# A change to a kernel

A Trainium2 kernel in raw Bass. Each change is traced through the code before it is run; then its result is given, and at the end why.

## The inputs

The reference program's inputs, by name, type and shape:

~~~text
x: float32 [4, 256, 256]
fside_BxS2xS2_0: float32 [4, 256, 256]
ctx_1024: float32 [4, 256, 128]
L0_attn_Wq: float32 [256, 256]
L0_attn_Wk: float32 [256, 256]
L0_attn_Wv: float32 [256, 256]
L0_attn_Wo: float32 [256, 256]
L0_ffn_w_gate: float32 [256, 1024]
L0_ffn_w_up: float32 [256, 1024]
L0_ffn_w_down: float32 [1024, 256]
L1_attn_norm_w: float32 [256]
L1_attn_W_skip: float32 [512, 256]
L1_attn_W_in: float32 [512, 256]
L1_attn_conv_w: float32 [512, 1, 4]
L1_attn_conv_b: float32 [512]
L1_attn_W_d1: float32 [128, 512]
L1_attn_W_d2: float32 [512, 128]
L1_attn_b_d2: float32 [512]
L1_attn_W_Bm: float32 [16, 512]
L1_attn_W_Cm: float32 [16, 512]
L1_attn_A_log: float32 [512, 16]
L1_attn_W_D: float32 [512]
L1_attn_W_out: float32 [256, 512]
L1_xattn_Wq: float32 [128, 128]
L1_xattn_bq: float32 [128]
L1_xattn_Wk: float32 [128, 128]
L1_xattn_bk: float32 [128]
L1_ffn_router_weight: float32 [32, 256]
L1_ffn_w_gate: float32 [32, 256, 96]
L1_ffn_w_up: float32 [32, 256, 96]
L1_ffn_w_down: float32 [32, 96, 256]
L1_ffn_sw_gate: float32 [256, 512]
L1_ffn_sw_up: float32 [256, 512]
L1_ffn_sw_down: float32 [512, 256]
L1_ffn_sgate_w: float32 [256, 1]
~~~

## The kernel

This version passes the check below. Parts that the changes do not touch are left out, as marked.

~~~python
from contextlib import ExitStack, contextmanager
import numpy as np
import concourse.bass as bass
from concourse import mybir
F32 = mybir.dt.float32
BF16 = mybir.dt.bfloat16
F32R = mybir.dt.float32r
ALU = mybir.AluOpType
ACT = mybir.ActivationFunctionType
AX = mybir.AxisListType
P = 128
B, S, D = 4, 256, 256
# ... lines 13 to 19 left out
EI, NS, R, KC = 512, 16, 128, 4
KE = EI // P
# ... lines 22 to 24 left out
HALF = T // 2
# ... lines 26 to 32 left out
NQ = 4
# ... lines 34 to 42 left out
    def credit(self, eng, passes=1):
        eng.sem_inc(self.sem, passes * self.per)
    def now(self, eng, i, k, lane=0):
        eng.wait_ge(self.sem, (i + 1) * self.per + lane * self.steps + k + 1)
    def before(self, eng, i, k, lane=0):
# ... lines 48 to 52 left out
def buffers(ctx, nc):
    def sb(name, shape, dt=F32):
        return ctx.enter_context(nc.sbuf_tensor(name, shape, dt))
    def ps(name, banks=1):
        return ctx.enter_context(nc.psum_tensor(name, [P, 512 * banks], F32))
# ... lines 58 to 72 left out
class Norm:
    def __init__(self, ctx, nc):
# ... lines 75 to 84 left out
        self.half = sb("plus_half", [P, B * TT])
# ... lines 86 to 109 left out
    def scaled(self, eng, r, b):
        eng.wait_ge(self.rstd_ready, r * B + b + 1)
        for t in range(TT * b, TT * (b + 1)):
            eng.tensor_scalar(self.XN[:, b, t % TT, :], self.X[:, b, t % TT, :],
                              self.mv[:, t, 0:1], self.rstd[:, t:t + 1],
                              ALU.subtract, ALU.mult).then_inc(self.xn_ready, 1)
    def vector(self, eng, r, beside=None):
# ... lines 117 to 122 left out
    def rstd_of(self, eng, r, b):
        at = slice(TT * b, TT * (b + 1))
# ... lines 125 to 128 left out
    def gpsimd(self, eng, r, whole=False):
# ... lines 130 to 146 left out
    def tensor(self, eng, r, banks, src=None, ready=None, per=1):
# ... lines 148 to 160 left out
    def scalar(self, eng, r, banks, scale=None, after=None):
# ... lines 162 to 173 left out
def split_product(eng, out, terms, start=True, stop=True):
# ... lines 175 to 178 left out
class SplitX:
# ... lines 180 to 183 left out
    def half(self, k, i):
        return tuple(x[:, k, i * HALF:(i + 1) * HALF] for x in (self.high, self.low))
    def scalar(self, eng, r, b):
        if b % 2:
            at = slice((b - 1) * S, (b + 1) * S)
# ... lines 189 to 194 left out
    def low_of(self, eng, b, bank=None):
        eng.wait_ge(self.high_ready, b + 1)
        at = slice(b * S, (b + 1) * S)
        whole = self.nm.xnT[:, :, at] if bank is None else bank[:, :].rearrange("p (k t) -> p k t", k=KD)
        eng.tensor_tensor(self.low[:, :, at], whole, self.high[:, :, at].bitcast(F32), ALU.subtract).then_inc(self.low_ready, 1)
    def vector(self, eng):
        for i in range(2):
            at = slice(i * HALF, (i + 1) * HALF)
# ... lines 203 to 219 left out
def load_weights(eng, w, dram):
    for name, (tile, sem) in w.items():
        eng.dma_start(tile[(slice(None),) * len(tile.shape)], dram[name]).then_inc(sem, 16)
def attention(nc, nm, w, split, dram, diag):
    with ExitStack() as ctx:
# ... lines 225 to 259 left out
        def widen_low(eng, name):
            high, low = wide[name]
            for k in range(KD):
                eng.wait_ge(w_high[name], k + 1)
                if name == "wq":
                    for r in range(2):
                        op = eng.scalar_tensor_tensor(twice(low, k)[:, :, r, :], once(name, k)[:, :, r, :], HD ** -0.5,
                                                      twice(high, k)[:, :, r, :].bitcast(F32), ALU.mult, ALU.subtract)
# ... lines 268 to 289 left out
        def _(eng):
            nm.sems.clear_stale(eng)
            eng.memset(nm.mhalf[:, :], -0.5).then_inc(nm.consts, 1)
            eng.memset(nm.half[:, :], 0.5).then_inc(nm.consts, 1)
# ... lines 294 to 322 left out
        def _(eng):
            def project(b, n):
                name, bank = ("wq", "wk")[n % 2], bank_of(b, n)
                for a in range(2):
                    at = slice((n // 2 * 2 + a) * P, (n // 2 * 2 + a + 1) * P)
# ... lines 328 to 337 left out
            def scores(step, pair):
# ... lines 339 to 342 left out
                for h in range(TT):
                    for part in (KH, KL):
                        for a in range(2):
                            at = slice(32 * (2 * pair + a), 32 * (2 * pair + a + 1))
# ... lines 347 to 358 left out
            def scoresT(step, pair):
# ... lines 360 to 363 left out
                for c in range(TT):
                    for n in range(3):
                        for a in range(2):
                            at = slice(32 * (2 * pair + a), 32 * (2 * pair + a + 1))
# ... lines 368 to 483 left out
        def _(eng):
# ... lines 485 to 488 left out
            def parts(b, n):
                i = 4 * b + n
                eng.wait_ge(high_r, i + 1)
                at = slice(n // 2 * 2, n // 2 * 2 + 2)
                bank = bank_of(b, n)[:, :].rearrange("p (a t) -> p a t", a=2)
                if n % 2 == 0:
                    tile = Q[:, b % 2, at, :]
                    eng.scalar_tensor_tensor(tile, tile.bitcast(F32), masks[:, 0:1], bank, ALU.mult, ALU.add).then_inc(part_r, 1)
# ... lines 497 to 507 left out
            def normalise(step):
# ... lines 509 to 517 left out
                for h in range(TT):
                    op = eng.tensor_tensor(
                        normed(b)[:, h, g * GH * HD:(g + 1) * GH * HD].rearrange("p (j c) -> p j c", j=GH),
                        view[:, h, :, 0:HD], rden[:, h, :, None].to_broadcast((P, GH, HD)), ALU.mult)
# ... lines 522 to 528 left out
            def weight_amax(b):
# ... lines 530 to 532 left out
                for at, channels in ((slice(0, 2), w["fsT"][0][:, b, :, :]), (slice(2, 3), w["ctxT"][0][:, b, :])):
# ... lines 534 to 577 left out
        def _(eng):
# ... lines 579 to 582 left out
            def keep_xnT(b, bank):
# ... lines 584 to 587 left out
                at = slice(b * S, (b + 1) * S)
# ... lines 589 to 658 left out
def quantised(nc, nm, w, dram):
    with ExitStack() as ctx:
# ... lines 661 to 695 left out
        def _(eng):
            nm.gpsimd(eng, 1)
            for l in lanes:
                rt_r.of(eng, l, 0)
                eng.tensor_tensor(root[:, l, :], ratio[:, l, :], nm.half[:, 0:2], ALU.pow).then_inc(root_r.sem, 1)
            for l in lanes:
                rt2_r.of(eng, l, 0)
                eng.tensor_tensor(root2[:, l, :], ratio2[:, l, :], nm.half[:, 0:1], ALU.pow).then_inc(root2_r.sem, 1)
# ... lines 704 to 812 left out
        def _(eng):
# ... lines 814 to 821 left out
            for l in lanes:
                amf_r.of(eng, l, 0)
                eng.tensor_tensor(ratio[:, l, :], amf[:, l, :], nm.recip_w[:, l, 0:2], ALU.mult).then_inc(rt_r.sem, 1)
# ... lines 825 to 829 left out
            for l in lanes:
# ... lines 831 to 835 left out
                eng.tensor_scalar(sc[:, l, :], ra[:, l, :], EPS_Q, 1.0 / QMAX, ALU.max, ALU.mult).then_inc(sc_r.sem, 1)
# ... lines 837 to 841 left out
            for l in lanes:
                xs_r.of(eng, l, 0)
                gu_r.of(eng, l, 0)
                eng.scalar_tensor_tensor(gd[:, l, :], K[l][1][:, 0:S], sc[:, l, 2:3], XS[:, l, :],
                                         ALU.mult, ALU.mult).then_inc(gd_r.sem, 1)
                eng.scalar_tensor_tensor(ud[:, l, :], K[l][1][:, S:2 * S], sc[:, l, 3:4], XS[:, l, :],
                                         ALU.mult, ALU.mult).then_inc(ud_r.sem, 1)
            for l in lanes:
                sg_r.of(eng, l, 0)
                ud_r.of(eng, l, 0)
                eng.tensor_tensor(aa[:, l, :], sg[:, l, :], ud[:, l, :], ALU.mult).then_inc(aa_r.sem, 1)
# ... lines 853 to 857 left out
                eng.tensor_tensor(ratio2[:, l, :], amf2[:, l, :], nm.recip_w[:, l, 2:3], ALU.mult).then_inc(rt2_r.sem, 1)
# ... lines 859 to 863 left out
            for l in lanes:
# ... lines 865 to 868 left out
                eng.tensor_scalar(sc2[:, l, :], ra2[:, l, :], EPS_Q, 1.0 / QMAX, ALU.max, ALU.mult).then_inc(sc2_r.sem, 1)
# ... lines 870 to 875 left out
            for l in lanes:
                yy_r.of(eng, l, 0)
                ws_r.of(eng, l, 0)
                for h in range(TT):
                    eng.scalar_tensor_tensor(yd[:, l, h, :], K[l][1][:, h * D:(h + 1) * D], sc2[:, l, h:h + 1], WS[:, l, :],
                                             ALU.mult, ALU.mult).then_inc(y_r.sem, 1)
# ... lines 882 to 885 left out
def sparse(nc, nm, w, dram):
    with ExitStack() as ctx:
# ... lines 888 to 890 left out
        C = sb("s_wins", [P, 6, HALF], BF16)
# ... lines 892 to 896 left out
        NB = 3
        GP, UP = [ps(f"s_gate{n}") for n in range(NB)], [ps(f"s_up{n}") for n in range(NB)]
        OUT = [ps(f"s_out{n}") for n in range(2)]
        NT, STEPS = HALF // P, 4
        g_ps, u_ps, sg_r, ab_r, h_r, c_r, w1_r, w2_r, hs_r, hh_r, hl_r, o_ps, x_added = (
            nm.sems.new(f"s_{n}") for n in ("gate_ps", "up_ps", "silu_r", "abs_r", "h_r", "wins_r", "sums1_r", "sums2_r",
# ... lines 903 to 916 left out
        def _(eng):
            nm.tensor(eng, 2, OUT)
            def gates(q, j):
                u, at = 4 * q + j, (4 * (q % 2) + j) * P
                if u >= NB:
                    eng.wait_ge(sg_r, u - NB + 1)
                    eng.wait_ge(h_r, u - NB + 1)
                for bank, name, c in ((GP[u % NB], "f_gate", g_ps), (UP[u % NB], "f_up", u_ps)):
                    split_product(eng, bank[:, :], [
                        (w[name + "_high"][:, k, at:at + P], w[name + "_low"][:, k, at:at + P],
                         *x.half(k, q // 2)) for k in range(KD)]).then_inc(c, 1)
            def downs(q):
                for j in range(4):
# ... lines 930 to 935 left out
                    for t in range(NT):
                        rows = slice(t * P, (t + 1) * P)
# ... lines 938 to 949 left out
        def _(eng):
# ... lines 951 to 957 left out
            for q in range(STEPS):
                for j in range(4):
                    u = 4 * q + j
                    eng.wait_ge(g_ps, u + 1)
                    if u >= 2:
                        eng.wait_ge(h_r, u - 1)
                    eng.activation(SG[:, u % 2, :], GP[u % NB][:, :], ACT.Silu).then_inc(sg_r, 1)
                    if q and j == 0:
                        highs(q - 1)
                    eng.wait_ge(h_r, u + 1)
# ... lines 968 to 972 left out
        def _(eng):
            nm.vector(eng, 2)
            x.vector(eng)
            def wins(q, a, b, n):
# ... lines 977 to 979 left out
                eng.tensor_tensor(C[:, n, :], A[:, a, :], A[:, b, :], ALU.is_ge).then_inc(c_r, 1)
# ... lines 981 to 990 left out
            for q in range(STEPS):
                for j in range(4):
# ... lines 993 to 997 left out
                    eng.tensor_tensor(H[:, j, :], SG[:, u % 2, :], UP[u % NB][:, :], ALU.mult).then_inc(h_r, 1)
# ... lines 999 to 1003 left out
                for j, (a, b) in enumerate(((0, 2), (5, 3), (2, 5), (4, 3))):
                    eng.tensor_tensor(W1[:, j, :], C[:, a, :], C[:, b, :], ALU.add).then_inc(w1_r, 1)
                for j, (a, b, op) in enumerate(((W1[:, 0, :], C[:, 4, :], ALU.add), (W1[:, 1, :], C[:, 0, :], ALU.subtract),
                                                (C[:, 1, :], W1[:, 2, :], ALU.subtract), (W1[:, 3, :], C[:, 1, :], ALU.add))):
                    eng.wait_ge(w1_r, 4 * q + j + 1)
                    eng.tensor_tensor(W2[:, j, :], a, b, op).then_inc(w2_r, 1)
                for j, (least, op) in enumerate(((2.0, ALU.is_ge), (1.0, ALU.is_ge), (0.0, ALU.is_ge), (1.0, ALU.is_le))):
# ... lines 1011 to 1013 left out
                    eng.scalar_tensor_tensor(HS[:, j, :], W2[:, j, :], least, H[:, j, :], op, ALU.mult).then_inc(hs_r, 1)
# ... lines 1015 to 1017 left out
def scan_inputs(nc, nm, w, dram, keep):
    with ExitStack() as ctx:
# ... lines 1020 to 1024 left out
        room = keep.M[:, 1, :, :, :].rearrange("p q k f -> p (q k f)").rearrange("p (a b k e) -> p a b k e", a=2, b=2, k=KD)
# ... lines 1026 to 1053 left out
        def half(t, e, i):
# ... lines 1055 to 1058 left out
        def _(eng):
            for i in range(2):
                bc_r.now(eng, i, 0)
                at = slice(i * HALF, (i + 1) * HALF)
                eng.dma_start(keep.c_dram[:, at], bc[NS:2 * NS, at]).then_inc(bc_out, 16)
                eng.wait_ge(bc_out, 16 * (i + 1))
                if i == 0:
                    for m in range(2):
                        keep.load_c(eng, m)
                    eng.wait_ge(keep.diag.zeroed, 16 * 2 * B)
                bt_r.now(eng, i, 1)
                for b in range(2 * i, 2 * i + 2):
                    keep.diag.write(eng, b, keep.bT)
                if i == 0:
                    eng.wait_ge(keep.diag.written, 16 * 4)
                    keep.load_m(eng, 0)
                    sk_ps.now(eng, 1, 3)
                    keep.load_m(eng, 1)
        @block.gpsimd
        def _(eng):
# ... lines 1079 to 1081 left out
            eng.tensor_tensor(sq[:, :], nm.rstd[:, :], nm.rstd[:, :], ALU.mult).then_inc(ms_ready, 1)
            eng.wait_ge(ms_ready, 1)
            eng.tensor_tensor(ss[:, :], sq[:, :], nm.mv[:, :, 1], ALU.mult).then_inc(ms_ready, 1)
# ... lines 1085 to 1093 left out
        def _(eng):
# ... lines 1095 to 1100 left out
            with eng.Fori(0, 2) as i:
                eng.wait_ge(x.low_ready, i + 1)
                for e in range(KE):
                    for bank, name, out_c, used in ((IN[e % 2], "m_in", in_ps, cin_r), (SK[e % 2], "m_skip", sk_ps, gt_r)):
                        (used.now(eng, i, e - 2) if e >= 2 else used.before(eng, i, e + 2))
                        cols = slice(e * P, (e + 1) * P)
                        split_product(eng, bank[:, :], [
                            (w_high[name][:, k, cols], w_low[name][:, k, cols], half(x.high, k, i), half(x.low, k, i))
                            for k in range(KD)]).then_inc(out_c.sem, 1)
            with eng.Fori(0, 2) as i:
                d1_r.before(eng, i, 0)
                for e in range(KE):
                    x2_r.now(eng, i, e)
                    mm = eng.matmul(D1[:, :], w["m_d1"][0][:, e, :], half(keep.x2, e, i), start=(e == 0), stop=(e == KE - 1))
                mm.then_inc(d1_ps.sem, 1)
                bt_r.before(eng, i, 1)
                for e in range(KE):
                    with fresh_addresses(nc):
                        mm = eng.matmul(BC[0:2 * NS, :], w["m_bc"][0][:, e, :], half(keep.x2, e, i), start=(e == 0),
# ... lines 1120 to 1139 left out
        def _(eng):
# ... lines 1141 to 1146 left out
            eng.activation(keep.A[:, :], a_log, ACT.Exp).then_inc(a_ready, 1)
            for e in range(KE):
                eng.activation(keep.skip[:, e, :], nm.ident[:, :], ACT.Copy, scale=w_d[:, e:e + 1])
            nm.scalar(eng, 3, D2, norm_w, after=x.scalar)
            nm.load_table(eng, ACT.Silu)
            with eng.Fori(0, 2) as i:
                for e in range(KE):
# ... lines 1154 to 1158 left out
                    eng.activation(half(keep.gate, e, i), SK[e % 2][:, :], ACT.Silu).then_inc(gt_r.sem, 1)
                    if e:
                        cv_r.now(eng, i, e - 1)
                        eng.activation(half(keep.x2, e - 1, i), cv[:, (e - 1) % 2, :, :].rearrange("p b t -> p (b t)"),
                                       ACT.Silu, bias=conv_b[:, e - 1:e]).then_inc(x2_r.sem, 1)
                cv_r.now(eng, i, KE - 1)
                eng.activation(half(keep.x2, KE - 1, i), cv[:, (KE - 1) % 2, :, :].rearrange("p b t -> p (b t)"),
                               ACT.Silu, bias=conv_b[:, KE - 1:KE]).then_inc(x2_r.sem, 1)
            with eng.Fori(0, 2) as i:
# ... lines 1168 to 1188 left out
                for n in range(2):
                    turned = BC[:, n * NBLK * NS:(n + 1) * NBLK * NS].rearrange("p (k q n) -> p q k n", k=NBLK, q=NQ)
                    with fresh_addresses(nc):
                        eng.activation(keep.bT[:, bass.ds(2 * i + n, 1), :, :, :].rearrange("p a q k n -> p (a q) k n"), turned,
                                       ACT.Copy).then_inc(bt_r.sem, 1)
        @block.vector
        def _(eng):
# ... lines 1196 to 1204 left out
            for t in range(NT):
                eng.wait_ge(nm.xn_ready, 3 * NT + t + 1)
                eng.tensor_scalar(XR[:, t // TT, t % TT, :], nm.XN[:, t // TT, t % TT, :], rms[:, t:t + 1], None,
                                  ALU.mult).then_inc(xr_ready, 1)
            low_weights(1, "m_skip")
            x.vector(eng)
            eng.wait_ge(padded, 1)
            eng.wait_ge(a_ready, 1)
            eng.tensor_scalar(keep.A[:, :], keep.A[:, :], -1.0, None, ALU.mult).then_inc(a_ready, 1)
            def relu_z(i, e):
                d2_ps.now(eng, i, e)
                az_r.now(eng, i, e)
                eng.tensor_scalar(half(keep.delta, e, i), D2[e % 2][:, :], b_d2[:, e:e + 1], 0.0, ALU.add, ALU.max)\
                   .then_inc(rz_r.sem, 1)
            def delta(i, e):
                lz_r.now(eng, i, e)
                rz_r.now(eng, i, e)
                eng.tensor_tensor(half(keep.delta, e, i), half(keep.delta, e, i), lz[:, e % 2, :], ALU.add).then_inc(dl_r.sem, 1)
            with eng.Fori(0, 2) as i:
                for e in range(KE):
                    cin_r.now(eng, i, e)
                    (x2_r.now(eng, i, e - 2) if e >= 2 else x2_r.before(eng, i, e + 2))
                    eng.tensor_scalar(cv[:, e % 2, :, :], cin[:, e % 2, :, 0:S], conv_w[:, e * KC:e * KC + 1], None,
                                      ALU.mult).then_inc(tap_r.sem, 1)
                    for q in range(1, KC):
                        tap_r.now(eng, i, 3 * e + q - 1)
                        eng.scalar_tensor_tensor(cv[:, e % 2, :, :], cin[:, e % 2, :, q:q + S],
                                                 conv_w[:, e * KC + q:e * KC + q + 1], cv[:, e % 2, :, :],
                                                 ALU.mult, ALU.add).then_inc((cv_r if q == KC - 1 else tap_r).sem, 1)
            with eng.Fori(0, 2) as i:
                bh_r.now(eng, i, 0)
                with fresh_addresses(nc):
                    eng.tensor_tensor(b_parts[:, :, 1, :], b_rows(i), b_parts[:, :, 0, :].bitcast(F32),
                                      ALU.subtract).then_inc(bl_r.sem, 1)
                for e in range(KE):
                    relu_z(i, e)
                for e in range(KE):
                    delta(i, e)
class Diagonals:
    def __init__(self, nc):
        self.dram = nc.dram_tensor("diag_scratch", (B, 2, TB * (ROW + NS // NQ)), F32, kind="Internal").ap()
        self.zeroed = nc.alloc_semaphore("m_diag_zeroed")
        self.written = nc.alloc_semaphore("m_diag_written")
    def region(self, b, g):
        return self.dram[b:b + 1, g:g + 1, :].rearrange("a c f -> (a c f)")
    def zero(self, eng, zeros):
        for b in range(B):
            for g in range(2):
                eng.dma_start(self.region(b, g).rearrange("(t f) -> t f", t=TB),
                              zeros.to_broadcast((TB, ROW + NS // NQ))).then_inc(self.zeroed, 16)
    def write(self, eng, b, bT):
        n = NS // NQ
        for g in range(2):
            places = self.region(b, g).rearrange("(t f) -> t f", t=TB)[:, 0:ROW].rearrange("t (c s) -> t c s", c=NQ * NBLK)
            eng.dma_start(places[:, :, 0:n], bT[g * TB:(g + 1) * TB, b, :, :, :].rearrange("p q k n -> p (q k) n"))\
               .then_inc(self.written, 16)
class Keep:
    def __init__(self, ctx, nc, w, diag):
        self.diag = diag
        sb, _ = buffers(ctx, nc)
        self.x2, self.gate = sb("m_x2T", [P, KE, T]), sb("m_gateT", [P, KE, T])
        self.delta = sb("m_deltaT", [P, KE, T])
        self.A = sb("m_A", [P, KE * NS])
        self.skip = sb("m_skip_diag", [P, KE, P])
        n = NS // NQ
        rows = sb("m_C", [P, 2, 2, n, S])
        third = w["m_wide"][0][:, :, :, :].rearrange("p a k e -> p (a k e)").rearrange("p (q n t) -> p q n t", q=2, n=n)
        self.C = [rows[:, 0, :, :, :], rows[:, 1, :, :, :], third]
        self.bT = sb("m_bT", [P, B, NQ, NBLK, n])
        self.c_in = [nc.alloc_semaphore(f"m_c_in{i}") for i in range(3)]
        self.M = sb("m_b_diag", [P, 2, NQ, NBLK, TB * n], F32R)
        self.m_in = [nc.alloc_semaphore(f"m_diag_in{i}") for i in range(2)]
        self.c_dram = nc.dram_tensor("c_scratch", (NS, T), F32, kind="Internal").ap()
    def load_c(self, eng, m):
        n, b, half = NS // NQ, m // 2, m % 2
        rows = self.c_dram[2 * half * n:2 * (half + 1) * n, b * S:(b + 1) * S].rearrange("(q n) t -> q n t", q=2)
        eng.dma_start(self.C[m % 3], rows[None, :, :, :].to_broadcast((P, 2, n, S))).then_inc(self.c_in[m % 3], 16)
    def load_m(self, eng, b):
        for g in range(2):
            rows = self.diag.region(b, g)[0:TB * ROW].rearrange("(t f) -> t f", f=ROW)
            eng.dma_start(self.M[g * TB:(g + 1) * TB, b % 2, :, :, :].rearrange("p q k f -> p (q k f)").bitcast(F32), rows)\
               .then_inc(self.m_in[b % 2], 16)
def scan(nc, nm, w, dram, keep):
    with ExitStack() as ctx:
# ... lines 1289 to 1295 stand in the diff
        ST = sb("m_dxT", [P, KE, NBLK, 2, P], F32R)
        room = nm.XN[:, :, :, :].rearrange("p b h f -> p (b h f)")
        dx = room[:, 0:2 * S].rearrange("p (r t) -> p r t", r=2)
        twice = room[:, 2 * S:6 * S].rearrange("p (r k g t) -> p r k g t", r=2, k=NBLK, g=2)
        yT = nm.xnT[:, :, :].rearrange("p r (e t) -> p r e t", e=KE)
        U = [ps(f"m_u{n}", 2) for n in range(2)]
        YA, YB, TP = [ps(f"m_y{n}") for n in range(2)], ps("m_y_crossed"), ps("m_dxT_ps")
        y_crossed = sb("m_y_crossed_sb", [P, 2, S])
        swap = sb("m_swap", [P, P])
        Y, O = ([bank[:, n * S:(n + 1) * S] for bank in YA] for n in range(2))
        LAST_O = [U[0][:, n * 2 * S:n * 2 * S + S] for n in range(TT)]
        sem = lambda n: nm.sems.new(n)
        dec_r, u_r, h_r, p_r, y_r = (sem(f"m_{n}_r") for n in ("decay", "u", "h", "p", "y"))
        dx_r, twice_r, high_r, low_r, tp_r = (sem(f"m_{n}") for n in ("dx_r", "dx_twice", "dxT_high", "dxT_low", "dxT_ps_r"))
        yT_r, o_r, x_r = (sem(f"m_{n}") for n in ("yT_r", "o_r", "x_r"))
        part_r, whole_r, swapped = (sem(f"m_{n}") for n in ("y_part_r", "y_whole_r", "y_swap_r"))
        block = ctx.enter_context(nc.Block())
        def at(k):
            return k // (KE * NQ), k // NQ % KE, k % NQ
        @block.sync
        def _(eng):
            keep.load_c(eng, 2)
            eng.wait_ge(keep.diag.written, 16 * 2 * B)
            for m in range(3, 2 * B):
                b, half = (m - 3) // 2, (m - 3) % 2
# ... lines 1321 to 1327 stand in the diff
            def repeat(p):
                eng.wait_ge(dx_r, p + 1)
                if p >= 2:
                    eng.wait_ge(tp_r, p - 1)
                eng.activation(twice[:, p % 2, :, :, :],
                               dx[:, p % 2, :].rearrange("p (k t) -> p k t", t=TB)[:, :, None, :].to_broadcast((P, NBLK, 2, TB)),
                               ACT.Copy).then_inc(twice_r, 1)
            def high(p):
                eng.wait_ge(tp_r, p + 1)
                if p >= KE:
                    eng.wait_ge(u_r, NQ * (p - KE) + NQ)
                eng.activation(ST[:, p % KE, :, 0, :], TP[:, :].rearrange("p (k e) -> p k e", k=NBLK), ACT.Copy).then_inc(high_r, 1)
            def decays(k):
                b, e, q = at(k)
                if k >= ND:
                    eng.wait_ge(h_r, k - ND + 1)
                for n in range(NN):
                    s = e * NS + q * NN + n
                    a = eng.activation(dec[:, k % ND, n, :], keep.delta[:, e, b * S:(b + 1) * S], ACT.Exp, scale=keep.A[:, s:s + 1])
                a.then_inc(dec_r, 1)
            def parts(slot):
                eng.wait_ge(y_r, NQ * slot + NQ)
                if slot >= 2:
                    eng.wait_ge(whole_r, slot - 1)
                eng.activation(y_crossed[:, slot % 2, :], YB[:, 0:S], ACT.Copy).then_inc(part_r, 1)
            for n in range(2):
                op = eng.activation(swap[:, n * P // 2:(n + 1) * P // 2], nm.ident[:, (1 - n) * P // 2:(2 - n) * P // 2], ACT.Copy)
            op.then_inc(swapped, 1)
            repeat(0)
            repeat(1)
            high(0)
            decays(0)
            repeat(2)
            high(1)
            decays(1)
            high(2)
            decays(2)
            for k in range(3, UNITS):
                slot, q = (k - 3) // NQ, (k - 3) % NQ
                if q == 0 and slot + AHEAD < SLOTS:
                    repeat(slot + AHEAD)
                if q == 2 and slot + AHEAD < SLOTS:
                    high(slot + AHEAD)
                decays(k)
                if k % NQ == 1 and k // NQ >= 2:
                    parts(k // NQ - 2)
            parts(SLOTS - 2)
            parts(SLOTS - 1)
        @block.gpsimd
        def _(eng):
            def product(p):
                b, e = p // KE, p % KE
                at_b = slice(b * S, (b + 1) * S)
                if p >= 2:
                    eng.wait_ge(twice_r, p - 1)
                eng.tensor_tensor(dx[:, p % 2, :], keep.delta[:, e, at_b], keep.x2[:, e, at_b], ALU.mult).then_inc(dx_r, 1)
            product(0)
# ... lines 1385 to 1398 stand in the diff
        @block.vector
        def _(eng):
            def low(p):
                eng.wait_ge(high_r, p + 1)
                eng.tensor_tensor(ST[:, p % KE, :, 1, :], TP[:, :].rearrange("p (k e) -> p k e", k=NBLK),
                                  ST[:, p % KE, :, 0, :].bitcast(F32), ALU.subtract).then_inc(low_r, 1)
            def gated(slot):
                b, e = slot // KE, slot % KE
                eng.wait_ge(whole_r, slot + 1)
                if e == 0 and b >= 2:
                    eng.wait_ge(o_r, TT * (b - 1))
                eng.tensor_tensor(yT[:, b % 2, e, :], Y[slot % 2], keep.gate[:, e, b * S:(b + 1) * S],
                                  ALU.mult).then_inc(yT_r, 1)
            def add(b, h):
                eng.wait_ge(o_r, TT * b + h + 1)
                o = O[(KE - 1 + h) % 2] if b < B - 1 else LAST_O[h]
                eng.tensor_tensor(nm.X[:, b, h, :], nm.X[:, b, h, :], o, ALU.add).then_inc(x_r, 1)
            def scans(k):
                b, e, q = at(k)
                eng.wait_ge(dec_r, k + 1)
                eng.wait_ge(u_r, k + 1)
                if k >= NB:
                    eng.wait_ge(y_r, k - NB + 1)
                inputs = U[k % 2][:, :].rearrange("p (t n) -> p n t", n=NN)
                for n in range(NN):
                    h = eng.tensor_tensor_scan(hb[:, k % NB, n, :], dec[:, k % ND, n, :], inputs[:, n, :], 0.0, ALU.mult, ALU.add)
                h.then_inc(h_r, 1)
            for p in range(AHEAD):
                low(p)
            for k in range(UNITS):
                slot, q = k // NQ, k % NQ
                scans(k)
                if q == 3 and slot + AHEAD < SLOTS:
                    low(slot + AHEAD)
                if q == 1 and slot >= 2:
                    gated(slot - 2)
                if q == 3 and slot > KE and slot % KE in (1, 2):
                    add(slot // KE - 1, slot % KE - 1)
            gated(SLOTS - 2)
            gated(SLOTS - 1)
            for b in range(B - 1):
                eng.wait_ge(x_r, TT * (b + 1))
                nm.statistics(eng, 4, b)
            for h in range(TT):
                add(B - 1, h)
            eng.wait_ge(x_r, TT * B)
            nm.statistics(eng, 4, B - 1)
        @block.tensor
        def _(eng):
            eng.wait_ge(w["m_out"][1], 16)
            def turn(p):
                eng.wait_ge(twice_r, p + 1)
                if p:
                    eng.wait_ge(low_r, p)
                for k in range(NBLK):
                    mm = eng.transpose(TP[:, k * P:(k + 1) * P], twice[:, p % 2, k, :, :].rearrange("p g t -> p (g t)"),
                                       nm.ident[:, :])
                mm.then_inc(tp_r, 1)
            def inputs(k):
                b, e, q = at(k)
                if k >= 2:
                    eng.wait_ge(h_r, k - 1)
                if q == 0:
                    eng.wait_ge(low_r, k // NQ + 1)
                if e == 0 and q == 0:
                    eng.wait_ge(keep.m_in[b % 2], 32 * (b // 2 + 1))
                for t in range(NBLK):
                    for a in range(2):
                        mm = eng.matmul(U[k % 2][:, t * TB * NN:(t + 1) * TB * NN], ST[:, e, t, a, :], M[:, b % 2, q, t, :],
                                        start=(a == 0), stop=(a == 1))
                mm.then_inc(u_r, 1)
            def skip(slot):
                b, e = slot // KE, slot % KE
                if slot >= 2:
                    eng.wait_ge(yT_r, slot - 1)
                if slot > KE and e in (1, 2):
                    eng.wait_ge(x_r, TT * (b - 1) + e)
                eng.matmul(Y[slot % 2], keep.skip[:, e, :], keep.x2[:, e, b * S:(b + 1) * S], start=True, stop=False,
                           skip_group_check=True)
            def sums(k):
# ... lines 1479 to 1485 stand in the diff
                        out = slice(64 * ((r + n) % 2), 64 * ((r + n) % 2 + 1))
                        bank = YB if n % 2 else YA[slot % 2]
                        mm = eng.matmul(bank[out, 0:S], nm.ident[rows, rows], hb[rows, k % NB, n, :],
                                        start=(q == 0 and n == 1), stop=(q == NQ - 1 and n == NN - 1), skip_group_check=True)
                mm.then_inc(y_r, 1)
            def whole(slot):
                eng.wait_ge(part_r, slot + 1)
                eng.matmul(Y[slot % 2], swap[:, :], y_crossed[:, slot % 2, :], start=False, stop=True,
                           skip_group_check=True).then_inc(whole_r, 1)
            def out_product(b, h, out, rows=range(KE)):
                eng.wait_ge(yT_r, min(KE * b + KE + h, SLOTS) if KE - 1 in rows else KE * b + KE - 1)
                for e in rows:
                    mm = eng.matmul(out, yT[:, b % 2, e, h * P:(h + 1) * P], w["m_out"][0][:, e, :],
                                    start=(e == 0), stop=(e == KE - 1))
                if KE - 1 in rows:
                    mm.then_inc(o_r, 1)
# ... lines 1502 to 1508 stand in the diff
                if LAG <= k < UNITS + LAG:
                    if (k - LAG) % NQ == 0:
                        skip((k - LAG) // NQ)
                    sums(k - LAG)
                if q == 1 and slot >= 2:
                    whole(slot - 2)
                if q == 2 and slot + AHEAD < SLOTS:
                    turn(slot + AHEAD)
                if q == 3 and KE < slot < SLOTS and slot % KE in (1, 2):
                    h = slot % KE - 1
                    out_product(slot // KE - 1, h, O[slot % 2])
            for h in range(TT):
                out_product(B - 1, h, LAST_O[h], range(KE - 1))
            for h in range(TT):
                out_product(B - 1, h, LAST_O[h], range(KE - 1, KE))
def selective_scan(nc, nm, w, dram, diag):
    with ExitStack() as ctx:
        keep = Keep(ctx, nc, w, diag)
        scan_inputs(nc, nm, w, dram, keep)
        nm.sems.next_phase()
        scan(nc, nm, w, dram, keep)
def context_attention(nc, nm, w, dram):
    with ExitStack() as ctx:
        sb, ps = buffers(ctx, nc)
        qkT = sb("c_qkT", [P, B, 2, S])
        nmax, sums, rs = sb("c_neg_max", [P, B, TT]), sb("c_sums", [P, B, TT]), sb("c_rsums", [P, B, TT])
        E, AN = sb("c_exp", [P, B, TT, S]), sb("c_probs", [P, B, TT, S])
        AT = sb("c_probsT", [P, B, KD, S])
        BANK = [ps(f"c_bank{b}") for b in range(B)]
        LN = [ps(f"c_ln{n}") for n in range(2)]
        q_ps, e_ps, t_ps, o_ps, qk_sb, ex, at_sb, mx, rs_r, an_r, x_added = (
            nm.sems.new(f"c_{n}") for n in ("qk_ps", "energy_ps", "turned_ps", "out_ps", "qk_sb", "exp", "probsT", "max",
                                            "rsums", "probs", "x_added"))
        qk = w["x_qk"][0]
        block = ctx.enter_context(nc.Block())
        @block.gpsimd
        def _(eng):
            nm.gpsimd(eng, 4)
            nm.sems.clear_stale(eng)
        @block.tensor
        def _(eng):
            eng.wait_ge(w["ctxT"][1], 16)
            eng.wait_ge(w["x_qk"][1], 16)
            for b in range(B):
                for n in range(2):
                    mm = eng.matmul(BANK[b][:, n * S:(n + 1) * S], qk[:, n * P:(n + 1) * P], w["ctxT"][0][:, b, :],
                                    start=True, stop=True)
                mm.then_inc(q_ps, 1)
            for b in range(B):
                eng.wait_ge(qk_sb, 2 * b + 2)
                for h in range(TT):
                    mm = eng.matmul(BANK[b][:, h * S:(h + 1) * S], qkT[:, b, 0, h * P:(h + 1) * P], qkT[:, b, 1, :],
                                    start=True, stop=True)
                mm.then_inc(e_ps, 1)
            nm.tensor(eng, 4, LN)
            for b in range(B):
                eng.wait_ge(an_r, TT * (b + 1))
                for h in range(TT):
                    for k in range(KD):
                        mm = eng.transpose(BANK[b][:, k * S + h * P:k * S + (h + 1) * P], AN[:, b, h, k * P:(k + 1) * P],
                                           nm.ident[:, :])
                mm.then_inc(t_ps, 1)
            eng.wait_ge(nm.xnT_ready, 5 * B)
            for b in range(B):
                eng.wait_ge(at_sb, b + 1)
                for h in range(TT):
                    at = b * S + h * P
                    for k in range(KD):
                        mm = eng.matmul(BANK[b][:, h * S:(h + 1) * S], nm.xnT[:, k, at:at + P], AT[:, b, k, :],
                                        start=(k == 0), stop=(k == KD - 1))
                mm.then_inc(o_ps, 1)
        @block.scalar
        def _(eng):
            for b in range(B):
                eng.wait_ge(q_ps, b + 1)
                for n in range(2):
                    eng.activation(qkT[:, b, n, :], BANK[b][:, n * S:(n + 1) * S], ACT.Identity,
                                   bias=qk[:, 2 * P + n:2 * P + n + 1]).then_inc(qk_sb, 1)
            for b in range(B):
                eng.wait_ge(mx, b + 1)
# ... lines 1589 to 1596 left out
        def _(eng):
# ... lines 1598 to 1603 left out
            for b in range(B):
# ... lines 1605 to 1607 left out
                for h in range(TT):
                    eng.tensor_scalar(AN[:, b, h, :], E[:, b, h, :], rs[:, b, h:h + 1], None, ALU.mult).then_inc(an_r, 1)
# ... lines 1610 to 1615 left out
def experts(nc, nm, w, dram, out):
    with ExitStack() as ctx:
# ... lines 1618 to 1685 left out
        def _(eng):
# ... lines 1687 to 1691 left out
            def share(i, slots, first, last):
                for r in range(slots):
                    eng.wait_ge(c_in[r][0], 16 * i + 16)
                    eng.wait_ge(c_in[r][1], 16 * i + 16)
                    for h in range(2):
# ... lines 1697 to 1699 left out
                        eng.tensor_tensor(AC[:, h, :], GU[:, h, :], CB[:, r, h * HALF:(h + 1) * HALF], ALU.mult).then_inc(ac_r.sem, 1)
            passes(eng, share)
        @block.tensor
        def _(eng):
# ... lines 1704 to 1719 left out
            def down(r, h, ready, start=False, stop=False):
                ready()
                at = slice(2 * KD * P, None)
                for t in range(HT):
                    n = h * HT + t
                    rows = slice(t * P, (t + 1) * P)
# ... lines 1726 to 1729 left out
            def chunks(i, slots, first, last):
                for u in range(2 * slots):
# ... lines 1732 to 1740 left out
                    for bank, at, cnt in ((GP[h], 0, g_ps), (UP[h], KD * P, u_ps)):
                        cols = lambda k: slice(at + k * P, at + (k + 1) * P)
                        split_product(eng, bank[:, :], [(WH[:, r, cols(k)], WL[:, r, cols(k)], *x.half(k, h))
# ... lines 1744 to 1796 left out
        def _(eng):
# ... lines 1798 to 1829 left out
            eng.tensor_tensor(SH[:, :, 0:NX], SH0[:, :, :], rtot[:, :, None].to_broadcast((P, NT, NX)), ALU.mult).then_inc(sh_r, 1)
# ... lines 1831 to 1835 left out
            def gated(i, slots, first, last):
                for u in range(2 * slots):
# ... lines 1838 to 1842 left out
                    eng.tensor_tensor(GU[:, u % 2, :], SG[:, u % 2, :], UP[u % 2][:, :], ALU.mult).then_inc(gu_r.sem, 1)
# ... lines 1844 to 1877 left out
def layout(i):
# ... lines 1879 to 1884 left out
    out = {
        "zeros": np.zeros((1, ROW + NS // NQ), np.float32),
# ... lines 1887 to 1929 left out
~~~

## The check

Each version is built for the chip and then run in the instruction-level simulator with its race detector on. The run must end, and the outputs must be finite and agree with the reference within bounds. A version can fail by a data race, a semaphore race, a deadlock, NaN or inf, wrong values, a read of memory that it has not written, or a refusal by the build. The simulator fills memory that was never written with NaN and refuses most reads of bytes that still belong to an earlier tile.

## Change 1, to the kernel above

~~~diff
--- before.py
+++ after.py
@@ -1289,7 +1289,7 @@
         sb, ps = buffers(ctx, nc)
         NN = NS // NQ
         UNITS, SLOTS, PAIRS = B * KE * NQ, B * KE, B * KE * NQ // 2
-        NB, ND, LAG, AHEAD = 6, 3, 5, 3
+        NB, ND, LAG, AHEAD = 6, 3, 4, 3
         dec = sb("m_decay", [P, ND, NN, S])
         hb = sb("m_h", [P, NB, NN, S])
         M = keep.M
@@ -1321,7 +1321,7 @@
                 if half and b + 2 < B:
                     eng.wait_ge(u_r, (b + 1) * KE * NQ)
                     keep.load_m(eng, b + 2)
-                eng.wait_ge(p_r, (b * KE + KE - 1) * 2 + half + 1)
+                eng.wait_ge(p_r, (b * KE + KE - 1) * NQ + 2 * half + 2)
                 keep.load_c(eng, m)
         @block.scalar
         def _(eng):
@@ -1385,14 +1385,17 @@
             product(1)
             product(2)
             product(3)
-            for j in range(PAIRS):
-                b, e, q = at(2 * j)
-                m = 2 * b + q // 2
-                eng.wait_ge(h_r, 2 * j + 2)
-                if e == 0:
+            for k in range(UNITS):
+                b, e, q = at(k)
+                m, j = 2 * b + q // 2, k // 2
+                eng.wait_ge(h_r, k + 1)
+                if e == 0 and q % 2 == 0:
                     eng.wait_ge(keep.c_in[m % 3], 16 * (m // 3) + 16)
-                at_h = slice(2 * j % NB, 2 * j % NB + 2)
-                eng.tensor_tensor(hb[:, at_h, :, :], hb[:, at_h, :, :], keep.C[m % 3], ALU.mult).then_inc(p_r, 1)
+                eng.tensor_tensor(hb[:, k % NB, :, :], hb[:, k % NB, :, :], keep.C[m % 3][:, q % 2, :, :],
+                                  ALU.mult).then_inc(p_r, 1)
+                if q % 2 == 0:
+                    continue
+                q -= 1
                 if q == 0 and j // 2 + 4 < SLOTS:
                     product(j // 2 + 4)
             nm.sems.clear_stale(eng)
@@ -1479,7 +1482,7 @@
                 slot, q = k // NQ, k % NQ
                 if q == 0 and slot:
                     eng.wait_ge(part_r, slot)
-                eng.wait_ge(p_r, k // 2 + 1)
+                eng.wait_ge(p_r, k + 1)
                 for n in range(NN):
                     for r in range(2):
                         rows = slice(64 * r, 64 * (r + 1))
@@ -1502,7 +1505,7 @@
             eng.wait_ge(swapped, 1)
             for p in range(AHEAD):
                 turn(p)
-            for k in range(UNITS + LAG + 1):
+            for k in range(UNITS + LAG + 2):
                 slot, q = k // NQ, k % NQ
                 if k < UNITS:
                     inputs(k)
~~~

### Trace

1. The diff, hunk by hunk.
- Constants: `LAG` goes from 5 to 4; NB=6, ND=3, AHEAD=3 stay.
- Sync: the `p_r` threshold before `load_c(m)` becomes `(b*KE+KE-1)*NQ + 2*half + 2`.
- GpSimd: the in-place multiply of `hb` by `keep.C` goes from 32 pairs to 64 units. This touches `hb`, `C`, `h_r`, `c_in`, `p_r` and the place of `product`.
- Tensor `sums`: the wait becomes `p_r >= k + 1`.
- Tensor loop: the range becomes `UNITS + LAG + 2`.

2. Sizes: B=4, KE=4 and NQ=4 give UNITS=64, SLOTS=16 and NN=4. The loop bound was 64+5+1=70 and is now 64+4+2=70, so k runs from 0 to 69. `sums(63)` falls at iteration 67. `whole(14)` falls at 65 (slot 16, q 1) and `whole(15)` at 69. All 64 sums and 16 wholes are issued.

3. GpSimd operands. `hb[:, k % NB, :, :]` is [128,4,256]. `keep.C[m]` is [P,2,4,S], for `rows[:, 0]` and for `third` ("p q n t") alike, so `C[m % 3][:, q % 2, :, :]` is [128,4,256]. `load_c` fetches states from `2*half*n` as "(q n)", so q%2 with m=2b+q//2 picks state group q. At k=0 it is C[0] part 0; k=3: C[1] part 1; k=18 (b=1, q=2): m=3, C[0] part 0; k=63: m=7, C[1] part 1. The operands are SBUF only, which GpSimd may access.

4. Are the odd units covered by a load wait? `if e == 0 and q % 2 == 0` waits at q=0 and q=2, and q=1 and q=3 use the same m and follow on that queue. The wait value 16*(m//3)+16 is unchanged: m=3 waits for 32 on c_in[0], its second load.

5. May sync overwrite C too early? m=3 replaces m=0, last read at b=0, e=3, q=1, which is k=13. The wait is 3*4+0+2=14, so unit 13 is finished. m=4 replaces m=1, last read at k=15, and waits for 16. m=7 replaces m=4 (b=2, half 0), last read at k=(8+3)*4+1=45, and waits for 46. Does that starve GpSimd? m=3 is needed at k=18 and released after 14; m=4 is needed at k=32 and released after 16, and after `u_r` 16, which needs only inputs(15). No cycle.

6. The handoffs of `hb`. Unit k waits `h_r >= k+1`, meaning scan k is complete. `sums(k)` waits `p_r >= k+1`, which is the multiply of that unit. `scans(k)` waits `y_r >= k-5`, so `sums(k-6)` has read slot k%6. For k=6, `y_r` >= 1 frees slot 0. `p_r` has one incrementing engine and now ends at 64. Its waiters in this phase, sync and `sums`, are both converted. The Q7 cores are not ordered between Pool instructions, but the next multiply of a slot waits for its scan, which waits for the `sums` that read the earlier multiply's output, and completion joins all eight cores.

7. `product`. After `q -= 1`, q==0 holds for original q=1, where j=k//2=2*slot and j//2=slot. At k=1 it gives product(4) and at k=45 product(15); k=49 gives 16, which is excluded. `dx[p%2]` is guarded by `twice_r >= p-1`. product(slot+4) needs repeat(slot+2), which scalar issues at its k=4*slot-1, so it is not held by later units.

8. With LAG=4, `sums(4s)` moves to iteration 4s+4 and waits `part_r >= s`. Can tensor block on scalar, which waits on tensor? `parts(s-1)` follows `decays(4s+5)`, which waits `h_r` 4s+3, scan 4s+2. Its inputs went out at iteration 4s+2. Ahead of it, `high(s+3)` needs `turn(s+3)`, at iteration 4s+2, and `u_r` 4s. `parts(s-1)` itself needs `y_r` 4s, from iteration 4s+3, and `whole_r` s-1, from `whole(s-2)` at 4s+1. All of them precede iteration 4s+4. First trip s=1: iteration 8, parts(0) after decays(9), `h_r` 7. Last trip s=15: iteration 64 waits 15, parts(14) needs `y_r` 60 (iteration 63) and `whole_r` 13 (whole(12), iteration 57). No cycle.

9. The vector side of that moment: scan(4s+2) is preceded by `gated(s-2)` at 4s+1, which waits `whole_r` s-1, issued at tensor iteration 4s+1. `low(s+2)` at 4s-1 needs `high(s+2)` at scalar 4s+1, reached with scan 4s-2. `low(s+3)` and `add` come after scan 4s+3, beyond what step 8 needs.

10. `skip(s)` also moves to 4s+4. It waits `yT_r >= s-1`, which is gated(s-2), the last reader of Y[s%2], issued at vector 4s+1. For s=5, 6, 9, 10, 13, 14 it waits `x_r`. At s=5 that is `x_r` 1, add(0,0) after scan 23 at vector, served by `out_product` at iteration 23; skip(5) is at iteration 24. `low(8)` before that add needs `high(8)` at scalar k=25, reached with `h_r` 22 for decays(24). Scan 23 needs `y_r` 18, from iteration 21. It closes, though with one iteration less room.

11. Accumulation bits: `O[n]` and `Y[n]` share bank YA[n], and by the Trainium skill (PSUM page) a starting matmul clears the bits of the whole bank in the quadrants it writes. Could `out_product` with start land inside an open Y group now? It writes O[s%2] at 4s+3. The group of slot s-2 closes with `whole(s-2)` at 4s+1, and that of slot s opens at 4s+4. Slot s-1, open then, is in the other bank. So no bits of a live partial sum are cleared. At iteration 23: whole(3) at 21, skip(5) at 24, bank 1 free.

12. Bank conflicts: `out_product` waits `yT_r` 4 for slot 5 and 5 for slot 6, so gated(s-2) has left the bank. `skip(s)` waits for `add` to leave it. YB is read by `parts(s-1)` and next written by sums(4s), held by `part_r` s. `y_crossed[s%2]` is held by `whole_r` s-1. Does `whole(s)` still follow all of its sums? sums(4s+3) is at 4s+7 and whole(s) at 4s+9.

13. Tail: the final `out_product` calls write U[0] after `yT_r` 15, so gated(14), which vector issues after all scans. The last rows wait `yT_r` 16, fed by whole(15) at 69 and parts(15), which needs `y_r` 64 and `whole_r` 14. Both are issued.

14. Weighing: no fault was found. The riskiest new point is `sums(4s)` at iteration 4s+4 beside the scalar copy of YB and the `out_product` start in the shared bank. `eng.wait_ge(part_r, slot)` closes the first. The place of `skip` after iteration 4s+3, with its `x_r` wait, closes the second. The forecast is a pass.

Verdict before the run: it passes the check (chance of passing: 91 in 100).

### Result

The version passed the check.

## Why change 1 passed

A near version deadlocked:

~~~text
DeadlockException: Deadlock detected!
simulate(): machine quiescent with 24 timeline(s) still parked — deadlock:
  core 0 I-5924: parked on SemWait { wait: SyncWait { sync_type: semaphore, id: 150, ant_name: Some("m_y_whole_r"), wait_mode: sem_ge_imm, wait_value: Some(16), wait_reg: None }, receive_overhead_ns: 7 }
  core 0 I-7330: parked on SemWait { wait: SyncWait { sync_type: semaphore, id: 146, ant_name: Some("m_yT_r"), wait_mode: sem_ge_imm, wait_value: Some(16), wait_reg: None }, receive_overhead_ns: 29 }
[cut]
~~~

From that version to this one:

~~~diff
--- before.py
+++ after.py
@@ -1506,5 +1506,5 @@
             for p in range(AHEAD):
                 turn(p)
-            for k in range(UNITS + LAG + 1):
+            for k in range(UNITS + LAG + 2):
                 slot, q = k // NQ, k % NQ
                 if k < UNITS:
~~~

The easiest place to break was the tensor drain loop. `whole(slot - 2)` is issued only at `q == 1 and slot >= 2`, so `whole(15)` needs slot 17, which is k = 4*17+1 = 69. The passing kernel had LAG=5 and `range(UNITS + LAG + 1)`, 70 trips that end at 69. With LAG=4 the same bound gives 69 trips that end at 68. `range(UNITS + LAG + 2)` restores 70.

The near version has the short bound. All sums are still issued, the last at k=67, but `whole(15)` never is, so `m_y_whole_r` stops at 15. That matches the parked wait for 16, likely `gated(15)` on vector. `yT_r` then stops at 15, and the second parked wait, `m_yT_r` for 16, is likely an `out_product` call with row `KE - 1`.

The deciding rule is in the code: the loop must reach the trip of its last call, and that trip does not depend on LAG.

The finer multiply also holds: scan k, multiply k and `sums(k)` are chained by `h_r >= k + 1` and `p_r >= k + 1`, and the sync threshold counts units. Opening slot s at iteration 4s+4 is held by `part_r`, `yT_r` and `x_r`, all fed by earlier tensor iterations.

On a chip. No chip run of this version is shown, and a pass in the simulator leaves that open.

The trace in hindsight. The forecast was right. Step 2 decided it by placing `whole(15)` at 69 in a 70-trip loop.
Step 8 is false in "`whole_r` s-1, from `whole(s-2)` at 4s+1": `parts(s-1)` waits for s-2, from `whole(s-3)` at 4s-3. Its own last trip, 13 from `whole(12)` at 57, is right.
Step 9 is false in "reached with scan 4s-2": `decays(4s)` waits `h_r` 4s-2, which is scan 4s-3. Its "`add` come after scan 4s+3" holds only for the `add` of slot s and leaves out the one of slot s-1: for s=6, `add(0, 0)` follows scan 23 and precedes scan 26, fed by `out_product` at iteration 23.
The pass settles the doubt about a wait cycle in the simulator.

To carry over. When a lag in a software-pipelined loop is shortened and the loop bound contains that lag, recompute the trip of every trailing call whose trip does not depend on the lag, and check that the bound still reaches the last one.
